# A change to a kernel

A Trainium2 kernel in raw Bass. Each change is traced through the code before it is run; then its result is given, and at the end why.

## The inputs

The reference program's inputs, by name, type and shape:

~~~text
x: float32 [6250, 128]
src: int32 [100000]
dst: int32 [100000]
edge_attr_16: float32 [100000, 16]
L0_gnn_Wq: float32 [128, 128]
L0_gnn_Wk: float32 [128, 128]
L0_gnn_Wv: float32 [128, 128]
L0_gnn_W0: float32 [128, 128]
L0_gnn_ln1_g: float32 [128]
L0_gnn_ln1_b: float32 [128]
L0_gnn_fc1_w: float32 [128, 512]
L0_gnn_fc1_b: float32 [512]
L0_gnn_fc2_w: float32 [512, 128]
L0_gnn_fc2_b: float32 [128]
L0_gnn_ln2_g: float32 [128]
L0_gnn_ln2_b: float32 [128]
L1_gnn_req_emb: float32 [1, 16]
L1_gnn_W1f: float32 [160, 128]
L1_gnn_b1f: float32 [128]
L1_gnn_W2f: float32 [128, 128]
L1_gnn_b2f: float32 [128]
L1_gnn_W1b: float32 [160, 128]
L1_gnn_b1b: float32 [128]
L1_gnn_W2b: float32 [128, 128]
L1_gnn_b2b: float32 [128]
L1_gnn_Wu: float32 [128, 128]
L1_gnn_bu: float32 [128]
L1_gnn_eps: float32 [1]
~~~

## The kernel

This version passes the check below. Parts that the changes do not touch are left out, as marked.

~~~python
from contextlib import ExitStack
import concourse.bass as bass
from concourse import mybir
F32 = mybir.dt.float32
BF16 = mybir.dt.bfloat16
I32 = mybir.dt.int32
ALU = mybir.AluOpType
ACT = mybir.ActivationFunctionType
AX_X = mybir.AxisListType.X
ds = bass.ds
P = 128
N = 6250
D = 128
E = 100000
H = 8
DH = D // H
FF = 512
FC = FF // P
EA = 16
HALF = E // 2
EPS = 1e-5
BIG = 1e30
AW = DH + 1
RW = H * AW
QKV = 3 * D
W = P
G = 14
CH = G * P
NW = N + W
PIECES = ((0, 4), (4, 3), (7, 4), (11, 3))
NP_ = len(PIECES)
PVA = 7
HW = H * G
RING = 4
TE = 112
NB0 = -(-E // CH)
ALL0 = (NB0 + 1) * CH
DB = CH + 2
DC = G + 2
LEAD = 2 * RING
ITERS0 = -(-(NB0 + N // W - LEAD) // RING)
assert RING * ITERS0 + LEAD + 4 <= TE <= P
BLK = -(-HALF // CH)
NB = 2 * BLK
# ... lines 45 to 47 left out
SKIP = NB * CH - (BASE1 + HALF)
HEAD1 = HALF - (CH - SKIP)
END1 = NB * CH
TF = 6
# ... lines 52 to 54 left out
EG = 7
KE = EG * EA
KR = KE - EA
EN = EG * D
NE = G // EG
MAGIC = 1.5 * 2 ** 23
FAR = 1e5
BASE = 8
LATE = 3 + 2 * (EG - 1)
EP, EQ = 80, 625
PT, PG = 49, 7
PGROUPS = PT // PG
PN = P * PT
FULL = N // PT
LAST = N - FULL * PT
assert PT == PG * PGROUPS and FULL == P - 1
WHOLE = 112
TAB = PN + W
def gnn_kernel(nc, x, src, dst, ea, wq, wk, wv, w0, ln1g, ln1b, fc1w, fc1b, fc2w, fc2b, ln2g, ln2b,
               req, w1f, b1f, w2f, b2f, w1b, b1b, w2b, b2b, wu, bu, eps, out):
    with ExitStack() as ctx:
        def dram(name, shape, dt):
            return nc.dram_tensor(name, shape, dt, kind="Internal").ap()
        def sb(name, shape, dt=F32):
            return ctx.enter_context(nc.sbuf_tensor(name, shape, dt))
        def sem(name):
            return ctx.enter_context(nc.semaphore(name))
# ... lines 82 to 91 left out
        xs = sb("xs", [P, PT * D])
        nodes = sb("nodes", [P, NW])
        identw = sb("identw", [P, 2 * P])
        ident = identw[:, 0:P]
        iota_row = sb("iota_row", [P, P])
        iota_col = sb("iota_col", [P, 1])
        ones = sb("ones", [P, P])
        w0_sb = sb("w0_sb", [P, D])
        fc1_sb = sb("fc1_sb", [P, FF])
        fc2_sb = sb("fc2_sb", [P, FC, D])
# ... lines 102 to 104 left out
        g2_rows = sb("g2_rows", [P, D])
        b2_row = sb("b2_row", [1, D])
# ... lines 107 to 122 left out
        ARENA = 32864
        arena = sb("arena", [P, ARENA])
        top = [0]
        def carve(n, start=None):
            if start is not None:
                top[0] = start
            a = arena[:, top[0]:top[0] + n]
            top[0] += n
            assert top[0] <= ARENA, top[0]
            return a
# ... lines 133 to 168 left out
        KVR = 3
# ... lines 170 to 176 left out
        FW = 2304
# ... lines 178 to 204 left out
        def node_buf(n):
            a = xs[:, used[0]:used[0] + n]
            used[0] += n
            assert used[0] <= PT * D
            return a
        xw = node_buf(RING * D)
# ... lines 211 to 214 left out
        h1Tr = node_buf(W)
        ffT = node_buf(FC * W)
        tq = node_buf(D)
        s3 = node_buf(D)
        x1 = node_buf(D)
        x1T = node_buf(W)
        sh = node_buf(RING * W)
# ... lines 222 to 224 left out
        mv = [node_buf(2) for _ in range(3)]
        neg = [node_buf(1) for _ in range(3)]
        lnv = [node_buf(1) for _ in range(3)]
        rstd = [node_buf(1) for _ in range(3)]
# ... lines 229 to 232 left out
        ps = ctx.enter_context(nc.psum_tensor("ps", [P, 8 * 512], F32))
        def bank(b, n=1):
            return ps[:, b * 512:(b + n) * 512]
# ... lines 236 to 242 left out
        s_pre = sem("s_pre"); s_d0 = sem("s_d0"); s_arr = sem("s_arr"); s_ea = sem("s_ea");
        s_mark = sem("s_mark"); s_markf = sem("s_markf"); s_markb = sem("s_markb")
        s_tab = sem("s_tab"); s_turn = sem("s_turn"); s_tab0 = sem("s_tab0")
        s_tabo = sem("s_tabo"); s_tabi = sem("s_tabi")
        s_dv = sem("s_dv"); s_wq = sem("s_wq"); s_init = sem("s_init")
        l_ix = [sem(f"l_ix{k}") for k in range(RING)]
        l_ld = [sem(f"l_ld{k}") for k in range(RING)]
        l_db = sem("l_db")
        l_qw = [sem(f"l_qw{k}") for k in range(2)]
        l_g = [[sem(f"l_g{u}_{k}") for k in range(NP_)] for u in range(RING)]
        l_hot = sem("l_hot"); l_sq = sem("l_sq"); l_hT = sem("l_hT"); l_q = sem("l_q"); l_prod = sem("l_prod")
        l_dif = sem("l_dif"); l_penl = sem("l_penl"); l_dcr = sem("l_dcr"); l_paqc = sem("l_paqc")
        l_ml = sem("l_ml"); l_lr = sem("l_lr"); l_xy = sem("l_xy"); l_cd = sem("l_cd"); l_d = sem("l_d"); l_e = sem("l_e")
        l_pva = sem("l_pva"); l_pvb = sem("l_pvb"); l_agg = sem("l_agg"); l_cur = sem("l_cur"); l_av = sem("l_av")
        l_ra = sem("l_ra"); l_avT = sem("l_avT"); l_over = sem("l_over")
        l_xw = [sem(f"l_xw{k}") for k in range(RING)]
        l_dd = sem("l_dd"); s_move = sem("s_move"); n_xn = sem("n_xn"); n_tq = sem("n_tq"); n_emb = sem("n_emb"); n_res = sem("n_res"); n_v1 = sem("n_v1"); n_n1 = sem("n_n1")
        n_hTp = sem("n_hTp"); n_hT = sem("n_hT"); n_xT = sem("n_xT"); n_fcp = sem("n_fcp"); n_f1s = sem("n_f1s")
        n_v2 = sem("n_v2"); n_s2 = sem("n_s2"); n_s3 = sem("n_s3"); n_v3 = sem("n_v3"); n_x1 = sem("n_x1")
        n_yp = sem("n_yp"); n_ys = sem("n_ys"); n_yo = sem("n_yo"); n_yfree = sem("n_yfree")
        n_b1 = sem("n_b1"); n_b1s = sem("n_b1s"); n_fc1 = sem("n_fc1"); n_al = sem("n_al")
        m_zero = sem("m_zero"); m_y = sem("m_y")
        m_ld = [sem(f"m_ld{k}") for k in range(RING)]
        m_at = [sem(f"m_at{k}") for k in range(RING)]
        m_ix = [sem(f"m_ix{k}") for k in range(RING)]
# ... lines 268 to 276 left out
        v3 = lambda a, b: a.rearrange("p (b c) -> p b c", b=b)
# ... lines 278 to 281 left out
        def bases(eng, *pairs):
            for s_, lag in pairs:
                eng.sem_inc(s_, BASE - lag)
        def counter(eng, name, start):
            c = eng.alloc_register(name)
            eng.reg_mov(c, start)
            return c
        def passes4(eng, one_pass, n, depth=3):
            for c in range(RING):
                one_pass(c, *(c - k if c >= k else None for k in range(depth + 1)))
            with eng.Fori(0, n) as i:
                for c in range(RING):
                    one_pass(c, *(i * RING + (c + RING - k) for k in range(depth + 1)))
            for c in range(depth):
                one_pass(c, *(n * RING + (c + RING - k) if k > c else None for k in range(depth + 1)))
        def passes8(eng, one_pass, n):
            for c in range(LEAD):
                one_pass(c % RING, *(c - k if c >= k else None for k in range(9)))
            with eng.Fori(0, n) as i:
                for c in range(RING):
                    one_pass(c, *(i * RING + (c + LEAD - k) for k in range(9)))
            for c in range(8):
                one_pass(c % RING, *(n * RING + (c + LEAD - k) if k > c else None for k in range(9)))
        def linker(eng, s_):
            made = eng.alloc_register("made")
            eng.reg_mov(made, 0)
            def link(ins, apart=False):
                ins.then_inc(s_, 1)
                eng.reg_add(made, made, 1)
                if apart:
                    eng.wait_ge(s_, 1)
                eng.wait_ge(s_, made)
            return link
        @block.sync
        def _(sp):
# ... lines 317 to 330 left out
            def store_rows(i):
                u = slots[i][0]
                sp.wait_ge(s_ca, acts(i * PG + PG - 1))
                sp.wait_ge(s_cv, vecs(i * PG + PG - 1))
                sp.dma_start(by_row(kvq_tab, i * PG, PG), kvst_s[:, u, :, :]).then_inc(s_kvo[u], 16)
            entry0 = lambda chunk, f, top_: sp.value_load(tab_sb[0][0:1, ds(chunk + f * TE, 1)], min_val=0, max_val=top_)
            by_lane = lambda a: a.rearrange("(p g) -> p g", g=G)
            def load_index(chunk, r):
                off = entry0(chunk, 0, NB * CH)
                sp.dma_start(v3(idx, RING)[:, r, :], by_lane(i0[ds(off, CH)])).then_inc(l_ix[r], 16)
            def load_heads(chunk, r):
                off = entry0(chunk, 0, NB * CH)
                sp.dma_start(v3(dcol, RING)[:, r, 0:G], by_lane(d0[ds(off, CH)])).then_inc(l_ld[r], 16)
                sp.dma_start(v3(dcol, RING)[:, r, G:DC], by_lane(d0[ds(off + G, CH)])[:, 0:2]).then_inc(l_ld[r], 16)
            def load_line(chunk):
                off = entry0(chunk, 0, NB * CH)
                sp.dma_start(dstb, d0[ds(off, DB)].rearrange("(a n) -> a n", a=1).to_broadcast([P, DB])).then_inc(l_db, 16)
            def load_queries(chunk, u):
                base = entry0(chunk, 1, N)
                sp.dma_start(v3(qwin, 2)[:, u, :], kvq_tab[ds(base, W), 2 * D:QKV]).then_inc(l_qw[u], 16)
            def first_loads():
                sp.wait_ge(s_tab0, 2)
                sp.wait_ge(s_arr, 16 * 3)
                sp.wait_ge(s_d0, 48)
                for c in range(RING):
                    off = sp.value_load(tab_sb[0][0:1, ds(c, 1)], min_val=0, max_val=NB * CH)
                    sp.dma_start(v3(idx, RING)[:, c, :], by_lane(i0[ds(off, CH)])).then_inc(l_ix[c], 16)
                    if c == 0:
                        sp.dma_start(dstb, d0[ds(off, DB)].rearrange("(a n) -> a n", a=1).to_broadcast([P, DB])).then_inc(l_db, 16)
                    if c < 2:
                        sp.dma_start(v3(dcol, RING)[:, c, 0:G], by_lane(d0[ds(off, CH)])).then_inc(l_ld[c], 16)
                        sp.dma_start(v3(dcol, RING)[:, c, G:DC], by_lane(d0[ds(off + G, CH)])[:, 0:2]).then_inc(l_ld[c], 16)
# ... lines 363 to 385 left out
            def load_features(chunk, r):
                base = entry0(chunk, 2, N - W)
                sp.dma_start(v3(xw, RING)[:, r, :], x[ds(base, W), :]).then_inc(l_xw[r], 16)
                lower = entry0(chunk, 3, W)
                sp.dma_start(v3(sh, RING)[:, r, :], moves[ds(lower, P), :]).then_inc(l_xw[r], 16)
            def store_y(chunk, u):
                base = entry0(chunk, 1, N)
                sp.wait_ge(s_init, 3)
                sp.wait_ge(n_ys, turned8)
                sp.wait_ge(s_init, 3)
                sp.wait_ge(n_yo, written)
                sp.sem_inc(n_yfree, 1)
                sp.dma_start(y_tab.rearrange("(n w) d -> n (w d)", w=2)[ds(base, W), :], v3(yst, 2)[:, u, :]).then_inc(n_yo, 16)
                sp.reg_add(written, written, 16)
            def load_chunk(chunk, r):
                off = sp.value_load(tab_sb[1][0:1, ds(TF * chunk, 1)], min_val=0, max_val=NB * CH)
                rows_at = sp.value_load(tab_sb[1][0:1, ds(TF * chunk + 5, 1)], min_val=0, max_val=E - CH)
                sp.dma_start(v3(eat, RING)[:, r, :], ea[ds(rows_at, CH), :].rearrange("(p g) f -> p (g f)", g=G)).then_inc(m_at[r], 16)
                sp.dma_start(v3(idx1, RING)[:, r, :], i1[ds(off, CH)].rearrange("(p g) -> p g", g=G)).then_inc(m_ix[r], 16)
                sp.dma_start(v3(dcol1, RING)[:, r, :], d1[ds(off, CH)].rearrange("(p g) -> p g", g=G)).then_inc(m_ld[r], 16)
            def sp_edges(r, new, a_, b_, c_, e_, f_, g_, h_, k_):
                u = r % 2
                if new is not None:
# ... lines 409 to 416 left out
                    sp.wait_ge(l_hT, formed)
                    load_line(new + 3)
                    sp.wait_ge(s_arr, 16 * 3)
                    sp.wait_ge(l_ml, ended)
                    load_index(new + 4, r)
                if new is None and a_ is not None:
                    sp.wait_ge(s_tabi, 48)
                    for c in range(RING):
                        load_chunk(c, c)
                if b_ is not None:
                    sp.wait_ge(s_tab0, 3)
                    sp.wait_ge(s_move, 32)
                    if g_ is not None:
                        sp.wait_ge(l_cd, seen)
                    load_features(b_, (r + 2) % RING)
                if k_ is not None:
                    store_y(k_, u)
                for c in (ended, picked, formed, seen, turned8):
                    sp.reg_add(c, c, 1)
                sp.reg_add(asked, asked, NP_)
                if type(new) is int and new < RING:
                    late_loads(new)
                if new is not None and r == RING - 1:
                    sp.reg_add(all_i, all_i, 16)
                    sp.reg_add(all_l, all_l, 64)
# ... lines 442 to 444 left out
            def late_loads(c):
                if c == 0:
# ... lines 447 to 451 left out
                    sp.dma_start(fc1_sb[:, :], fc1w).then_inc(s_wn, 16)
                    sp.dma_start(fc2_sb[:, :, :], fc2w.rearrange("(c p) d -> p c d", p=P)).then_inc(s_wn, 16)
                if c == 1:
                    sp.wait_ge(s_tabo, 48)
                    sp.dma_start(tab_sb[1][:, :], tab1.rearrange("(a e) f -> a (e f)", a=1)).then_inc(s_tabi, 16)
                    sp.dma_start(nj[1][:, :], neg1.rearrange("(a e) -> a e", a=1).to_broadcast([P, TE])).then_inc(s_tabi, 16)
                    sp.dma_start(way_sb[:, :], ways.rearrange("(a e) f -> a (e f)", a=1).to_broadcast([P, 2 * TE])).then_inc(s_tabi, 16)
                    sp.dma_start(g2_rows[:, :], row(ln2g).to_broadcast([P, D])).then_inc(s_wn, 16)
                    sp.dma_start(b2_row[:, :], row(ln2b)).then_inc(s_wn, 16)
                    sp.dma_start(fc1b_sb[:, :], fc1b.rearrange("(c p) -> p c", p=P), allow_slow_non_contiguous=True).then_inc(s_wn, 16)
                    for k, t in enumerate((ln1g, ln1b, fc2b)):
                        sp.dma_start(ln1_cols[:, k:k + 1], t.rearrange("(p a) -> p a", a=1)).then_inc(s_wn, 16)
# ... lines 464 to 482 left out
            for r in range(RING):
                sp.wait_ge(s_init, 3)
                sp.wait_ge(l_ix[r], all_i)
                sp.wait_ge(l_ld[r], all_d if r < 2 else all_f)
            sp.wait_ge(s_init, 3)
            sp.wait_ge(l_db, all_l)
            sp.wait_ge(l_qw[0], all_e)
            sp.wait_ge(l_qw[1], all_e)
            sp.sem_inc(l_over, 1)
            sp.wait_ge(s_init, 3)
            sp.wait_ge(n_yo, written)
            sp.sem_inc(m_y, 1)
# ... lines 495 to 500 left out
            sp.sem_inc(f_dma, 32)
            def sp_msgs(r, new, a_, b_, c_):
                u = r % 2
                if new is not None:
# ... lines 505 to 526 left out
        def _(pool):
            g = nc.gpsimd
            g.memset(identw[:, :], 0.0).then_inc(s_const, 1)
            g.memset(ones[:, :], 1.0).then_inc(s_const, 1)
            pool.wait_ge(s_const, 2)
            g.affine_select(out=identw[:, :], in_=identw[:, :], compare_op=ALU.not_equal, fill=1.0, base=0,
                            pattern=[[-1, 2 * P]], channel_multiplier=1).then_inc(s_const, 1)
            g.iota(iota_row[:, :], [[1, P]], base=0, channel_multiplier=0, allow_small_or_imprecise_dtypes=True).then_inc(s_const, 1)
            g.iota(iota_col[:, :], [[0, 1]], base=0, channel_multiplier=1, allow_small_or_imprecise_dtypes=True).then_inc(s_const, 1)
            g.iota(iota_r, [[RING, 64]], base=0, channel_multiplier=0, allow_small_or_imprecise_dtypes=True).then_inc(s_const, 1)
            g.memset(fill, 0.0).then_inc(s_pool, 1)
            pool.wait_ge(s_pool, 1)
# ... lines 539 to 547 left out
            pool.dma_start(d0[1:1 + E].rearrange("(h p c) -> p h c", h=2, c=EQ), v3(dstf, 2)[0:EP]).then_inc(s_d0, 16)
            def by_edge(to, fills, halves):
                for a0, a1 in ((HALF, BASE1), (LAST1, LAST1 + SKIP), (END1, ALL1)):
                    pool.dma_start(one(to[a0:a1]), fills(a1 - a0)).then_inc(s_ea, 16)
                pool.dma_start(to[0:HALF].rearrange("(p c) -> p c", c=EQ), halves[0:EP, 0, :]).then_inc(s_ea, 16)
                full, part = divmod(HEAD1, EQ)
                pool.dma_start(to[BASE1:BASE1 + full * EQ].rearrange("(p c) -> p c", c=EQ), halves[0:full, 1, :]).then_inc(s_ea, 16)
                pool.dma_start(one(to[BASE1 + full * EQ:BASE1 + HEAD1]), halves[full:full + 1, 1, 0:part]).then_inc(s_ea, 16)
                rest = LAST1 + SKIP + EQ - part
                pool.dma_start(one(to[LAST1 + SKIP:rest]), halves[full:full + 1, 1, part:EQ]).then_inc(s_ea, 16)
                pool.dma_start(to[rest:END1].rearrange("(p c) -> p c", c=EQ), halves[full + 1:EP, 1, :]).then_inc(s_ea, 16)
# ... lines 559 to 632 left out
            def gather_edges(r):
                pool.wait_ge(l_over, 4)
                pool.wait_ge(m_ix[r], landed)
                pool.wait_ge(m_agg, slot_free)
                for k, (s0, n) in enumerate(PIECES):
                    for t in range(s0, s0 + n):
                        g.indirect_dma_start(yg_s[:, r, t, :], None, y_tab,
                                             bass.IndirectOffsetOnAxis(ap=v3(idx1, RING)[:, r, t:t + 1], axis=0)).then_inc(m_g[r][k], 16)
                pool.reg_add(slot_free, slot_free, 1)
            def gather_ring():
                for r in range(RING):
                    gather_edges(r)
                pool.reg_add(landed, landed, 16)
# ... lines 646 to 653 left out
            def load_marks(at, start, n):
                starts = dst[start:start + n * CH].rearrange("(b c) -> c b", c=CH)[0:1, :]
                act.dma_start(marki[:, at:at + n], starts, allow_slow_non_contiguous=True).then_inc(s_mark, 16)
            def load_mark(at, start):
                act.dma_start(marki[:, at:at + 1], one(dst[start:start + 1])).then_inc(s_mark, 16)
# ... lines 659 to 667 left out
            def act_first(i):
                act.wait_ge(s_xTp, i + 1)
                a.activation(v3(xT, 2)[:, i % 2, :], bank(0, 2)[:, 0:PG * P], ACT.Copy).then_inc(s_xT, 1)
# ... lines 671 to 727 left out
            def asked_from(chunk):
                return not (type(chunk) is int and chunk < 2)
            def penalties(u, r):
                act.wait_ge(l_dif, plus1)
                steps = v3(dif0, 2)[:, u, :]
                a.activation(v3(pen, RING)[:, r, :], steps, ACT.Copy, scale=-BIG)
                a.activation(v3(penl, RING)[:, r, 0:HW].rearrange("p (h g) -> p h g", h=H)[:, :, 1:G],
                             steps[:, None, 1:G].to_broadcast([P, H, G - 1]), ACT.Copy, scale=-BIG).then_inc(l_penl, 1)
                act.reg_add(plus1, plus1, 1)
            def unit(at):
                link(a.activation(lnv[at], mv[at][:, 1:2], ACT.Ln, bias=eps_ln[:, :]))
                return a.activation(rstd[at], lnv[at], ACT.Exp, scale=-0.5)
            def normalised(to, rows_, at):
                link(unit(at))
                link(a.activation(shift[at], neg[at], ACT.Identity, scale=rstd[at]))
                return a.activation(to, rows_, ACT.Identity, scale=rstd[at], bias=shift[at])
# ... lines 744 to 839 left out
            def act_rows(chunk, r, before):
                u = r % 2
                act.wait_ge(m_ld[r], landed_)
                act.wait_ge(m_hot, before)
                a.activation(dcr1, v3(dcol1, RING)[:, r, :], ACT.Identity, bias=nj[1][:, ds(chunk, 1)]).then_inc(m_dcr, 1)
                a.activation(v3(sel, 2)[:, u, :], way_sb[:, ds(chunk * 2, 2)], ACT.Copy).then_inc(m_sel, 1)
            def act_attr(u, made_):
                act.wait_ge(m_eTp, made_)
                a.activation(v3(eaT, 2)[0:KE, u, :], bank(4)[0:KE, 0:NE * P], ACT.Copy).then_inc(m_eT, 1)
            def act_relu(u, k):
                s0, n = PIECES[k]
                act.wait_ge(m_hid, mixed_)
                a.activation(yg_s[:, u, s0:s0 + n, :], yg_s[:, u, s0:s0 + n, :], ACT.Relu).then_inc(m_con, 1)
                act.reg_add(mixed_, mixed_, 1)
# ... lines 854 to 882 left out
        def _(pe):
# ... lines 884 to 889 left out
            def pe_first(i):
                pe.wait_ge(s_x[(i + 1) // 2], 16)
                if i == 0:
                    pe.wait_ge(s_xb[0], 32)
                if i == 1:
                    pe.wait_ge(s_xb[1], 16)
                if i:
                    pe.wait_ge(s_xT, i)
                for t in range(PG):
                    j = i * PG + t
                    last = tp(bank(0, 2)[:, t * P:(t + 1) * P], xs[:, j * D:(j + 1) * D], ident[:, :])
                last.then_inc(s_xTp, 1)
            def turn_table():
                pe.wait_ge(s_tab, 1)
                for f in range(2):
                    tp(bank(7)[0:1, (f + 1) * TE:(f + 2) * TE], tbe[0:TE, f:f + 1], ident[0:TE, 0:TE])
                mm(bank(7)[:, 3 * TE:4 * TE], ones[0:TE, :], diag[0:TE, :]).then_inc(s_turn, 1)
# ... lines 907 to 935 left out
            for k in range(2):
                mm(bank(2)[:, k * D:(k + 1) * D], w2u[:, k * D:(k + 1) * D], w2wu[:, 2 * D:3 * D])
            mm(bank(3)[0:2, 0:D], b2col[:, :], w2wu[:, 2 * D:3 * D]).then_inc(s_wmm, 1)
            pe.wait_ge(s_init, 3)
            pe.wait_ge(s_wcp, 4)
            n0 = pe.value_load(iters_sb[0:1, 0:1], min_val=1, max_val=ITERS0)
# ... lines 942 to 960 left out
            window = counter(pe, "pe_window", 16)
            def queries(u, k, again):
                s0, n = PIECES[k]
                if k == 0:
                    pe.wait_ge(s_init, 3)
                    pe.wait_ge(l_qw[u], window)
                    pe.wait_ge(l_hT, plus1)
                if again:
                    pe.wait_ge(l_prod, read_)
                    pe.reg_add(read_, read_, 1)
                for t in range(n):
                    last = mm(bank(k % 2)[:, t * D:(t + 1) * D], hotT_s[:, u, s0 + t, :], v3(qwin, 2)[:, u, :])
                last.then_inc(l_q, 1)
                if k == NP_ - 1:
                    pe.reg_add(plus1, plus1, 1)
                    if u:
                        pe.reg_add(window, window, 16)
            def pe_edges(r, new, a_, b_, c_, e_, f_, g_, h_, k_):
# ... lines 979 to 987 left out
                if type(new) is int and new == 6:
                    pe.wait_ge(n_fc1, 2)
                    pe.wait_ge(n_b1s, FC)
                if type(new) is int and new == 7:
                    pe.wait_ge(s_w4, 16 * LATE)
                if a_ is not None:
                    ends = ml_s[:, (r + 3) % RING, :, :]
                    pe.wait_ge(l_ml, minus1)
                    tp(left_right[0:H, 0:P], ends[:, :, G - 1], ident[:, :])
                    tp(left_right[0:H, P:2 * P], ends[:, :, 0], ident[:, :]).then_inc(l_lr, 1)
                if k_ is not None and not (type(k_) is int and k_ == 0):
                    pe.wait_ge(n_ys, minus9)
# ... lines 1000 to 1002 left out
                if k_ is not None:
                    pe.wait_ge(n_x1, minus8)
                    last = tp(bank(3)[:, W:2 * W], x1, ident[:, :])
                if g_ is not None or k_ is not None:
# ... lines 1007 to 1009 left out
                if e_ is not None:
                    pe.wait_ge(l_avT, minus4)
                    mm(seven[:, W:2 * W], aggT, w0_sb[:, :], start=True, stop=False)
                    pe.wait_ge(s_init, 3)
                    pe.wait_ge(l_xw[r], seen_x)
                    last = mm(seven[:, W:2 * W], v3(sh, RING)[:, r, :], v3(xw, RING)[:, r, :], start=False, stop=True)
# ... lines 1016 to 1030 left out
                if k_ is not None:
                    pe.wait_ge(n_xT, minus8)
                    pe.wait_ge(n_xn, minus8)
                    mm(bank(3)[:, 2 * W:4 * W], x1T, w1x[:, :]).then_inc(n_yp, 1)
                if b_ is not None:
                    pe.wait_ge(l_hot, minus2)
                    if c_ is not None:
                        pe.wait_ge(l_cur, minus3)
                    pe.wait_ge(l_pva, minus2)
                    for t in range(G):
                        if t == PVA:
                            pe.wait_ge(l_pvb, minus2)
                        last = mm(sums, hot_s[:, u, t, :], contrib_s[:, u, t * RW:(t + 1) * RW], start=(t == 0), stop=(t == G - 1))
                    last.then_inc(l_agg, 1)
                pe.wait_ge(s_init, 3)
                if h_ is not None:
                    pe.wait_ge(n_s3, minus7)
                if b_ is not None:
                    pe.wait_ge(l_d, minus2)
                if c_ is not None:
                    pe.wait_ge(l_av, minus3)
                if a_ is not None:
                    pe.wait_ge(l_xy, minus1)
                    tp(six[:, 0:H], xb[0:H, 0:P], ident[0:H, 0:H])
                    last = tp(six[:, H:2 * H], yb[0:H, 1:P + 1], ident[0:H, 0:H])
                if c_ is not None:
                    last = mm(six[0:1, 2 * H:2 * H + RW], uc[:, w:w + 1], cur_s[:, w, :])
                    if new is not None or e_ is not None:
                        pe.wait_ge(n_res, now)
                    tp(seven[:, 0:W], av, ident[:, :]).then_inc(l_ra, 1)
                if g_ is not None:
                    mm(six[:, 3 * W:4 * W], v3(sh, RING)[:, (r + 2) % RING, :], v3(xw, RING)[:, (r + 2) % RING, :], start=True, stop=False)
                    mm(six[:, 3 * W:4 * W], ones[0:1, :], b2_row[0:1, :], start=False, stop=True)
                    pe.wait_ge(n_f1s, minus6)
                    for c in range(FC):
                        mm(six[:, 2 * W:3 * W], v3(ffT, FC)[:, c, :], fc2_sb[:, c, :], start=(c == 0), stop=False)
                    last = mm(six[:, 2 * W:3 * W], h1Tr, ident[:, :], start=False, stop=True)
                if a_ is not None or c_ is not None or g_ is not None:
                    last.then_inc(l_cd, 1)
                if new is not None:
                    queries(w, 0, True)
                    queries(w, 1, True)
                for c in (now, minus1, minus2, minus3, minus4, minus6, minus7, minus8, minus9):
                    pe.reg_add(c, c, 1)
            for k in range(2):
                queries(0, k, False)
            passes8(pe, pe_edges, n0)
            mm(bank(1)[0:1, 0:1], ones[:, 0:1], ones[:, 0:1]).then_inc(l_over, 1)
            pe.wait_ge(l_over, 4)
            pe.wait_ge(s_w3, 32)
            pe.wait_ge(s_w4, 16 * LATE)
            pe.wait_ge(s_tabi, 48)
            n1 = pe.value_load(iters_sb[0:1, 1:2], min_val=1, max_val=ITERS1)
# ... lines 1084 to 1095 left out
            def attr_T(r):
                pe.wait_ge(m_at[r], landed_)
                for k in range(NE):
                    last = tp(bank(4)[0:KE, k * P:(k + 1) * P], eat_s[:, r, k * KE:(k + 1) * KE], ident[:, :])
                last.then_inc(m_eTp, 1)
            def attr(u, j, way):
                s0, n = PIECES[j]
                k, a0 = divmod(s0, EG)
                mm(bank(j)[:, 0:n * D], eaT_s[:, u, k * P:(k + 1) * P], w1blk[:, ds(way + a0 * D, n * D)]).then_inc(m_u, 1)
            def pe_msgs(r, new, a_, b_, c_):
                u = r % 2
                w = 1 - u
# ... lines 1108 to 1122 left out
                if a_ is not None:
# ... lines 1124 to 1130 left out
                    mm(to, w2u[:, 2 * D:3 * D], nodes[:, ds(base, W)], start=False, stop=False)
                    mm(to, dbu[:, :], deg[0:2, ds(base, W)], start=False, stop=True).then_inc(f_o, 1)
                if b_ is not None:
                    pe.wait_ge(f_x, prev)
                    if c_ is not None:
                        pe.wait_ge(f_out, older)
                    tp(bank(5)[:, 0:D], outT, ident[:, :]).then_inc(f_tp, 1)
                if new is not None:
                    if r == 1:
# ... lines 1140 to 1154 left out
        def _(dve):
# ... lines 1156 to 1235 left out
            for i in range(PGROUPS):
# ... lines 1237 to 1243 left out
                if i == 2:
                    dve.wait_ge(s_turn, 1)
                    v.tensor_copy(tab_sb[0][0:1, 0:2 * TE], bank(7)[0:1, TE:3 * TE]).then_inc(s_tab0, 1)
                    link(v.tensor_copy(nj[0][:, :], bank(7)[:, 3 * TE:4 * TE]))
                    ts(njc[:, :], nj[0][:, :], iota_col[:, :], None, ALU.subtract).then_inc(s_tab0, 1)
            bases(dve, (n_tq, 0), (n_v1, 0), (n_v2, 0), (n_v3, 0), (n_s3, 0))
            bases(dve, (l_hot, 0), (l_prod, 0), (l_dif, 0), (l_ml, 0), (l_xy, 0), (l_d, 0), (l_pva, 0), (l_pvb, 0), (l_av, 0))
# ... lines 1251 to 1260 left out
            dve.wait_ge(s_wq, 3)
            dve.wait_ge(s_init, 3)
            n0 = dve.value_load(iters_sb[0:1, 0:1], min_val=1, max_val=ITERS0)
            now = counter(dve, "dve_now", BASE + 1)
            minus1 = counter(dve, "dve_minus1", BASE)
            minus2 = counter(dve, "dve_minus2", BASE - 1)
            minus3 = counter(dve, "dve_minus3", BASE - 2)
            minus4 = counter(dve, "dve_minus4", BASE - 3)
            minus6 = counter(dve, "dve_minus6", BASE - 5)
            minus7 = counter(dve, "dve_minus7", BASE - 6)
            minus8 = counter(dve, "dve_minus8", BASE - 7)
            piece_ = counter(dve, "dve_piece", BASE + 1)
            landed4 = counter(dve, "dve_landed4", 16 * 4)
            landed3 = counter(dve, "dve_landed3", 16 * 3)
            landed_h = counter(dve, "dve_landed_h", 32)
            kv_s = kv.rearrange("p (u g d) -> p u g d", u=RING, g=G)
            hot_s = s_hot.rearrange("p (u g n) -> p u g n", u=2, g=G)
            contrib_s = contrib.rearrange("p (u g h w) -> p u g h w", u=2, g=G, h=H)
            dcol_s, dcr_s, paq_s = v3(dcol, RING), v3(dcr, 2), v3(paq, RING)
            pen_s, penl_s, sco_s, ml_s, fac_s, cur_s = v3(pen, RING), v3(penl, RING), v3(sco, RING), v3(ml, RING), v3(fac, RING), v3(cur, 2)
            scan, stt = v.tensor_tensor_scan, v.scalar_tensor_tensor
            byh = lambda t: t.rearrange("p (h g) -> p h g", h=H)
            def steps(u, r):
                dve.wait_ge(s_init, 3)
                dve.wait_ge(l_ld[r], landed_h)
                tt(v3(dif0, 2)[:, u, :], dcol_s[:, r, 1:DC], dcol_s[:, r, 0:DC - 1], ALU.subtract).then_inc(l_dif, 1)
                if r == RING - 1:
                    dve.reg_add(landed_h, landed_h, 32)
            def scores(r, k):
                s0, n = PIECES[k]
                keys = kv_s[:, r, s0:s0 + n, 0:D]
                dve.wait_ge(l_g[r][k], landed4 if n == 4 else landed3)
                dve.wait_ge(l_q, piece_)
                tt(keys, v3(bank(k % 2)[:, 0:n * D], n), keys, ALU.mult).then_inc(l_prod, 1)
                dve.wait_ge(l_prod, piece_)
                done = v.tensor_reduce(sco_s[:, r, :].rearrange("p (h g) -> p g h", h=H)[:, s0:s0 + n, :],
                                       keys.rearrange("p g (h w) -> p g h w", h=H), AX_X, ALU.add)
                if k == NP_ - 1:
                    link(done)
                dve.reg_add(piece_, piece_, 1)
            def local_max(r):
                fl, pl = mx[0], penl_s[:, r, :]
                dve.wait_ge(l_penl, now)
                link(scan(fl, pl[:, 0:HW], sco_s[:, r, :], -BIG, op0=ALU.add, op1=ALU.max))
                scan(ml_s[:, r, ::-1], pl[:, HW:0:-1], fl[:, ::-1], -BIG, op0=ALU.add, op1=ALU.max).then_inc(l_ml, 1)
            def across(r):
                pa, qa = paq_s[0:H, r, 0:P], paq_s[0:H, r, P:2 * P]
                dve.wait_ge(l_lr, minus1)
                dve.wait_ge(n_res, minus1)
                link(v.tensor_copy(xb[0:H, 0:1], xb[0:H, P:P + 1]))
                scan(xb[0:H, 1:P + 1], pa, bank(4)[0:H, 0:P], xb[0:H, 0:1], op0=ALU.add, op1=ALU.max)
                scan(yb[0:H, 0:P][:, ::-1], qa[:, ::-1], bank(4)[0:H, P:2 * P][:, ::-1], -BIG, op0=ALU.add, op1=ALU.max).then_inc(l_xy, 1)
            def differences(r):
                pl, pn, sc, mb = penl_s[:, r, :], pen_s[:, r, :], sco_s[:, r, :], ml_s[:, r, :]
                m1, m2 = mx[1], mx[2]
                left, right = bank(6)[:, 0:H], bank(6)[:, H:2 * H]
                dve.wait_ge(l_cd, minus2)
                link(stt(byh(mb)[:, :, 0], left, pn[:, 0:1], byh(mb)[:, :, 0], ALU.add, ALU.max))
                link(scan(m1, pl[:, 0:HW], mb, -BIG, op0=ALU.add, op1=ALU.max))
                link(stt(byh(m1)[:, :, G - 1], right, pn[:, G:G + 1], byh(m1)[:, :, G - 1], ALU.add, ALU.max))
                link(scan(m2[:, ::-1], pl[:, HW:0:-1], m1[:, ::-1], -BIG, op0=ALU.add, op1=ALU.max))
                tt(dif, sc, m2, ALU.subtract)
                stt(dcar[0:1, :], left[0:1, :], pn[0:1, 0:1], byh(m2)[0:1, :, 0], ALU.add, ALU.subtract).then_inc(l_d, 1)
            def averages(u, r, c_):
                sums = cur_s[:, u, :].rearrange("p (h w) -> p h w", h=H)
                dve.wait_ge(l_cur, minus3)
                if not (type(c_) is int and c_ == 0):
                    dve.wait_ge(l_ra, minus4)
                    dve.wait_ge(l_cd, minus2)
                    link(stt(ctmp[0:1, :].rearrange("p (h w) -> p h w", h=H), bank(6)[0:1, 2 * H:2 * H + RW].rearrange("p (h w) -> p h w", h=H),
                             hot_s[0:1, u, 0, 0:1], fac_s[0:1, r, :, None].to_broadcast([1, H, AW]), ALU.mult, ALU.mult))
                    link(tt(cur_s[0:1, u, :], cur_s[0:1, u, :], ctmp[0:1, :], ALU.add))
                link(ts(rden, sums[:, :, DH], 1e-9, None, ALU.add))
                link(v.reciprocal(rden, rden))
                tt(av.rearrange("p (h w) -> p h w", h=H), sums[:, :, 0:DH], rden[:, :, None].to_broadcast([P, H, DH]), ALU.mult).then_inc(l_av, 1)
            def masks(u):
                dve.wait_ge(l_dcr, minus2)
                tt(hot_s[:, u, :, :], columns[:, None, :].to_broadcast([P, G, P]), dcr_s[:, u, :, None].to_broadcast([P, G, P]),
                   ALU.is_equal).then_inc(l_hot, 1)
            def weighted(u, r):
                for s0, s1, done in ((0, PVA, l_pva), (PVA, G, l_pvb)):
                    tt(contrib_s[:, u, s0:s1, :, 0:DH], kv_s[:, r, s0:s1, D:2 * D].rearrange("p g (h w) -> p g h w", h=H),
                       weights.rearrange("p (g h) -> p g h", g=G)[:, s0:s1, :, None].to_broadcast([P, s1 - s0, H, DH]), ALU.mult).then_inc(done, 1)
            def moments(at, rows_):
                link(v.bn_stats(stat[at], rows_), apart=True)
                return v.bn_aggr(mv[at], stat[at])
            def dve_edges(r, new, a_, b_, c_, e_, f_, g_, h_, k_):
                u = r % 2
                if type(new) is int and new == 5:
                    dve.wait_ge(n_b1, 1)
                    dve.wait_ge(s_wn, 16 * 9)
                    ts(fc1_sb[:, :], fc1_sb[:, :], ln1_cols[:, 0:1], None, ALU.mult).then_inc(n_fc1, 1)
                    tt(ln1_cols[:, 2:3], ln1_cols[:, 2:3], ln1_cols[:, 1:2], ALU.add).then_inc(n_fc1, 1)
                if new is not None:
                    scores(r, 0)
                if b_ is not None:
                    differences((r + 2) % RING)
                if f_ is not None:
                    dve.wait_ge(n_res, minus1)
                    if not (type(f_) is int and f_ == 0):
                        dve.wait_ge(n_n1, minus6)
                    link(moments(0, v3(res, 2)[:, 1 - u, :]))
                    ts(neg[0], mv[0][:, 0:1], -1.0, None, ALU.mult).then_inc(n_v1, 1)
                if new is not None:
                    scores(r, 1)
                if h_ is not None:
                    dve.wait_ge(l_cd, minus2)
                    moments(1, bank(6)[:, 2 * W:3 * W]).then_inc(n_v2, 1)
                    dve.wait_ge(n_v2, minus7)
                    stt(tq, bank(6)[:, 2 * W:3 * W], mv[1][:, 0:1], g2_rows[:, :], ALU.subtract, ALU.mult).then_inc(n_tq, 1)
                if new is not None:
                    steps(1 - u, (r + 1) % RING)
                if b_ is not None:
                    dve.wait_ge(l_e, minus2)
                    if a_ is not None:
                        dve.wait_ge(l_lr, minus1)
                    masks(u)
                    weighted(u, (r + 2) % RING)
                if h_ is not None:
                    dve.wait_ge(n_tq, minus7)
                    dve.wait_ge(n_s2, minus7)
                    if not (type(h_) is int and h_ == 0):
                        dve.wait_ge(n_x1, minus8)
                    stt(s3, tq, rstd[1], bank(6)[:, 3 * W:4 * W], ALU.mult, ALU.add).then_inc(n_s3, 1)
                    dve.wait_ge(n_s3, minus7)
                    link(moments(2, s3))
                    ts(neg[2], mv[2][:, 0:1], -1.0, None, ALU.mult).then_inc(n_v3, 1)
                if a_ is not None:
                    across((r + 3) % RING)
                if c_ is not None:
                    averages(1 - u, (r + 1) % RING, c_)
                if new is not None:
                    scores(r, 2)
                    scores(r, 3)
                    local_max(r)
                    if r == RING - 1:
                        dve.reg_add(landed4, landed4, 16 * 4)
                        dve.reg_add(landed3, landed3, 16 * 3)
                for c in (now, minus1, minus2, minus3, minus4, minus6, minus7, minus8):
                    dve.reg_add(c, c, 1)
            steps(0, 0)
            passes8(dve, dve_edges, n0)
            v.memset(mark[:, 0:1], 0.0).then_inc(l_over, 1)
# ... lines 1404 to 1418 left out
            def dve_hot(u, formed):
                dve.wait_ge(m_dcr, formed)
                link(tt(hot1_s[:, u, :, :], columns1[:, None, :].to_broadcast([P, G, W]), dcr1[:, :, None].to_broadcast([P, G, W]),
                        ALU.is_equal))
                v.tensor_reduce(v3(hsum, 2)[:, u, :], hot1_s[:, u, :, :].rearrange("p g n -> p n g"), AX_X, ALU.add).then_inc(m_hot, 1)
            def hidden_rows(u, j):
                s0, n = PIECES[j]
                dve.wait_ge(m_g[u][j], landed4 if n == 4 else landed3)
                dve.wait_ge(m_u, block_)
                rows_ = yg_s[:, u, s0:s0 + n, :]
                tt(rows_, v3(bank(j)[:, 0:n * D], n), rows_, ALU.add).then_inc(m_hid, 1)
                dve.reg_add(block_, block_, 1)
            def dve_msgs(r, new, a_, b_, c_):
                u = r % 2
                w = 1 - u
# ... lines 1434 to 1459 left out
                if c_ is not None:
                    dve.wait_ge(f_sd, older)
                    dve.wait_ge(f_dma, stored)
                    link(v.reciprocal(norm3[3], norm3[2]))
                    ts(v3(fout, 2)[:, w, :], bank(5)[:, 0:D], norm3[1][:, 0:1], norm3[3], ALU.subtract, ALU.mult).then_inc(f_out, 1)
                    dve.reg_add(stored, stored, 16)
                for c in (last_, now, next_, prev, older):
# ... lines 1467 to 1472 left out
_INS = ['x', 'src', 'dst', 'edge_attr_16', 'L0_gnn_Wq', 'L0_gnn_Wk', 'L0_gnn_Wv', 'L0_gnn_W0', 'L0_gnn_ln1_g',
# ... lines 1474 to 1476 left out
_OUTS = [((6250, 128), 'float32')]
def kernel(**inputs):
# ... lines 1479 to 1484 left out
    for name in _INS:
        a = _np.ascontiguousarray(inputs[name])
        arrays[f"in_{name}_dram"] = a
        args.append(nc.dram_tensor(f"in_{name}_dram", a.shape, _mybir.dt.from_np(a.dtype), kind="ExternalInput").ap())
    for i, (shape, dtype) in enumerate(_OUTS):
        dt = _mybir.dt.from_np(_np.dtype(dtype))
        args.append(nc.dram_tensor(f"out_{i}_dram", shape, dt, kind="ExternalOutput").ap())
# ... lines 1492 to 1496 left out
~~~

## The check

Each version is built for the chip and then run in the instruction-level simulator with its race detector on. The run must end, and the outputs must be finite and agree with the reference within bounds. A version can fail by a data race, a semaphore race, a deadlock, NaN or inf, wrong values, a read of memory that it has not written, or a refusal by the build. The simulator fills memory that was never written with NaN and refuses most reads of bytes that still belong to an earlier tile.

## Change 1, to the kernel above

~~~diff
--- before.py
+++ after.py
@@ -252,7 +252,7 @@
         l_g = [[sem(f"l_g{u}_{k}") for k in range(NP_)] for u in range(RING)]
         l_hot = sem("l_hot"); l_sq = sem("l_sq"); l_hT = sem("l_hT"); l_q = sem("l_q"); l_prod = sem("l_prod")
         l_dif = sem("l_dif"); l_penl = sem("l_penl"); l_dcr = sem("l_dcr"); l_paqc = sem("l_paqc")
-        l_ml = sem("l_ml"); l_lr = sem("l_lr"); l_xy = sem("l_xy"); l_cd = sem("l_cd"); l_d = sem("l_d"); l_e = sem("l_e")
+        l_ml = sem("l_ml"); l_lr = sem("l_lr"); l_xy = sem("l_xy"); n_fc2 = sem("n_fc2"); l_cd = sem("l_cd"); l_d = sem("l_d"); l_e = sem("l_e")
         l_pva = sem("l_pva"); l_pvb = sem("l_pvb"); l_agg = sem("l_agg"); l_cur = sem("l_cur"); l_av = sem("l_av")
         l_ra = sem("l_ra"); l_avT = sem("l_avT"); l_over = sem("l_over")
         l_xw = [sem(f"l_xw{k}") for k in range(RING)]
@@ -426,7 +426,9 @@
                 if b_ is not None:
                     sp.wait_ge(s_tab0, 3)
                     sp.wait_ge(s_move, 32)
-                    if g_ is not None:
+                    if new is None:
+                        sp.wait_ge(n_fc2, 1 if a_ is not None else 2)
+                    elif g_ is not None:
                         sp.wait_ge(l_cd, seen)
                     load_features(b_, (r + 2) % RING)
                 if k_ is not None:
@@ -1042,8 +1044,11 @@
                             pe.wait_ge(l_pvb, minus2)
                         last = mm(sums, hot_s[:, u, t, :], contrib_s[:, u, t * RW:(t + 1) * RW], start=(t == 0), stop=(t == G - 1))
                     last.then_inc(l_agg, 1)
+                if new is not None:
+                    queries(w, 0, True)
+                drains = new is None
                 pe.wait_ge(s_init, 3)
-                if h_ is not None:
+                if h_ is not None and (a_ is not None or not drains):
                     pe.wait_ge(n_s3, minus7)
                 if b_ is not None:
                     pe.wait_ge(l_d, minus2)
@@ -1058,17 +1063,24 @@
                     if new is not None or e_ is not None:
                         pe.wait_ge(n_res, now)
                     tp(seven[:, 0:W], av, ident[:, :]).then_inc(l_ra, 1)
+                if drains and (a_ is not None or c_ is not None):
+                    last.then_inc(l_cd, 1)
                 if g_ is not None:
-                    mm(six[:, 3 * W:4 * W], v3(sh, RING)[:, (r + 2) % RING, :], v3(xw, RING)[:, (r + 2) % RING, :], start=True, stop=False)
-                    mm(six[:, 3 * W:4 * W], ones[0:1, :], b2_row[0:1, :], start=False, stop=True)
+                    to = bank(u) if drains else six
+                    if drains and h_ is not None:
+                        pe.wait_ge(s_init, 3)
+                        pe.wait_ge(n_s3, minus8)
+                    mm(to[:, 3 * W:4 * W], v3(sh, RING)[:, (r + 2) % RING, :], v3(xw, RING)[:, (r + 2) % RING, :], start=True, stop=False)
+                    mm(to[:, 3 * W:4 * W], ones[0:1, :], b2_row[0:1, :], start=False, stop=True)
                     pe.wait_ge(n_f1s, minus6)
                     for c in range(FC):
-                        mm(six[:, 2 * W:3 * W], v3(ffT, FC)[:, c, :], fc2_sb[:, c, :], start=(c == 0), stop=False)
-                    last = mm(six[:, 2 * W:3 * W], h1Tr, ident[:, :], start=False, stop=True)
-                if a_ is not None or c_ is not None or g_ is not None:
+                        mm(to[:, 2 * W:3 * W], v3(ffT, FC)[:, c, :], fc2_sb[:, c, :], start=(c == 0), stop=False)
+                    last = mm(to[:, 2 * W:3 * W], h1Tr, ident[:, :], start=False, stop=True)
+                    if drains:
+                        last.then_inc(n_fc2, 1)
+                if not drains and (a_ is not None or c_ is not None or g_ is not None):
                     last.then_inc(l_cd, 1)
                 if new is not None:
-                    queries(w, 0, True)
                     queries(w, 1, True)
                 for c in (now, minus1, minus2, minus3, minus4, minus6, minus7, minus8, minus9):
                     pe.reg_add(c, c, 1)
@@ -1270,6 +1282,7 @@
             minus7 = counter(dve, "dve_minus7", BASE - 6)
             minus8 = counter(dve, "dve_minus8", BASE - 7)
             piece_ = counter(dve, "dve_piece", BASE + 1)
+            drained = counter(dve, "dve_drained", 1)
             landed4 = counter(dve, "dve_landed4", 16 * 4)
             landed3 = counter(dve, "dve_landed3", 16 * 3)
             landed_h = counter(dve, "dve_landed_h", 32)
@@ -1351,44 +1364,73 @@
                     dve.wait_ge(s_wn, 16 * 9)
                     ts(fc1_sb[:, :], fc1_sb[:, :], ln1_cols[:, 0:1], None, ALU.mult).then_inc(n_fc1, 1)
                     tt(ln1_cols[:, 2:3], ln1_cols[:, 2:3], ln1_cols[:, 1:2], ALU.add).then_inc(n_fc1, 1)
-                if new is not None:
-                    scores(r, 0)
-                if b_ is not None:
-                    differences((r + 2) % RING)
-                if f_ is not None:
+                from_six = new is not None or a_ is not None
+                ffo = bank(6) if from_six else bank(1 - u)
+                def first_moments():
                     dve.wait_ge(n_res, minus1)
                     if not (type(f_) is int and f_ == 0):
                         dve.wait_ge(n_n1, minus6)
                     link(moments(0, v3(res, 2)[:, 1 - u, :]))
                     ts(neg[0], mv[0][:, 0:1], -1.0, None, ALU.mult).then_inc(n_v1, 1)
-                if new is not None:
-                    scores(r, 1)
-                if h_ is not None:
-                    dve.wait_ge(l_cd, minus2)
-                    moments(1, bank(6)[:, 2 * W:3 * W]).then_inc(n_v2, 1)
+                def second_centred():
+                    if from_six:
+                        dve.wait_ge(l_cd, minus2)
+                    else:
+                        dve.wait_ge(n_fc2, drained)
+                        dve.reg_add(drained, drained, 1)
+                    moments(1, ffo[:, 2 * W:3 * W]).then_inc(n_v2, 1)
                     dve.wait_ge(n_v2, minus7)
-                    stt(tq, bank(6)[:, 2 * W:3 * W], mv[1][:, 0:1], g2_rows[:, :], ALU.subtract, ALU.mult).then_inc(n_tq, 1)
-                if new is not None:
-                    steps(1 - u, (r + 1) % RING)
-                if b_ is not None:
-                    dve.wait_ge(l_e, minus2)
-                    if a_ is not None:
-                        dve.wait_ge(l_lr, minus1)
-                    masks(u)
-                    weighted(u, (r + 2) % RING)
-                if h_ is not None:
+                    stt(tq, ffo[:, 2 * W:3 * W], mv[1][:, 0:1], g2_rows[:, :], ALU.subtract, ALU.mult).then_inc(n_tq, 1)
+                def second_sum():
                     dve.wait_ge(n_tq, minus7)
                     dve.wait_ge(n_s2, minus7)
                     if not (type(h_) is int and h_ == 0):
                         dve.wait_ge(n_x1, minus8)
-                    stt(s3, tq, rstd[1], bank(6)[:, 3 * W:4 * W], ALU.mult, ALU.add).then_inc(n_s3, 1)
+                    stt(s3, tq, rstd[1], ffo[:, 3 * W:4 * W], ALU.mult, ALU.add).then_inc(n_s3, 1)
                     dve.wait_ge(n_s3, minus7)
                     link(moments(2, s3))
                     ts(neg[2], mv[2][:, 0:1], -1.0, None, ALU.mult).then_inc(n_v3, 1)
-                if a_ is not None:
-                    across((r + 3) % RING)
-                if c_ is not None:
-                    averages(1 - u, (r + 1) % RING, c_)
+                if new is None:
+                    if b_ is not None:
+                        dve.wait_ge(l_agg, minus4)
+                        if a_ is not None:
+                            dve.wait_ge(l_lr, minus1)
+                        masks(u)
+                        differences((r + 2) % RING)
+                        dve.wait_ge(l_e, minus2)
+                        weighted(u, (r + 2) % RING)
+                    if a_ is not None:
+                        across((r + 3) % RING)
+                    if h_ is not None:
+                        second_centred()
+                    if c_ is not None:
+                        averages(1 - u, (r + 1) % RING, c_)
+                    if f_ is not None:
+                        first_moments()
+                    if h_ is not None:
+                        second_sum()
+                else:
+                    scores(r, 0)
+                    if b_ is not None:
+                        differences((r + 2) % RING)
+                    if f_ is not None:
+                        first_moments()
+                    scores(r, 1)
+                    if h_ is not None:
+                        second_centred()
+                    steps(1 - u, (r + 1) % RING)
+                    if b_ is not None:
+                        dve.wait_ge(l_e, minus2)
+                        if a_ is not None:
+                            dve.wait_ge(l_lr, minus1)
+                        masks(u)
+                        weighted(u, (r + 2) % RING)
+                    if h_ is not None:
+                        second_sum()
+                    if a_ is not None:
+                        across((r + 3) % RING)
+                    if c_ is not None:
+                        averages(1 - u, (r + 1) % RING, c_)
                 if new is not None:
                     scores(r, 2)
                     scores(r, 3)
~~~

### Trace

1. The hunks, in order.
   - Hunk 1 adds semaphore `n_fc2`.
   - Hunk 2: in the drain, SP's `load_features` waits on `n_fc2` (1, then 2) where it waited on `l_cd`. It writes ring slots `xw` and `sh`.
   - Hunk 3: PE issues `queries(w, 0, True)` (bank 0) right after `l_agg`. The `n_s3` wait is skipped in drain passes without `a_`.
   - Hunk 4: in the drain, `l_cd` is raised only for `a_`/`c_`. The `g_` matmuls go to `bank(u)` and raise `n_fc2`, after a new wait on `n_s3, minus8`.
   - Hunk 5 adds DVE register `drained`, starting at 1.
   - Hunk 6 splits the DVE pass into helpers, gives the drain its own order, reads `ffo`, and adds a wait on `l_agg, minus4`.

2. Trip numbering. `passes8` gives lags 0..8 to `new, a_, b_, c_, e_, f_, g_, h_, k_`. With M = 8 + 4n passes, drain pass c (t = M + c, u = c % 2) has `a_` for c=0, `b_` for c≤1, `c_` for c≤2, `f_` for c≤4, `g_` for c≤5, `h_` for c≤6 and `k_` for c≤7. On DVE `now` is 9+t, so `minusK` means chunk t-K.

3. Does `n_fc2` count match its waits? PE raises it in c=0..5, giving 1..6. DVE waits only when `from_six` is false, so c=1..6, with `drained` = 1..6. In c=1 `h_` is chunk M-6, which was `g_` in c=0: value 1. In c=6 it is chunk M-1, `g_` in c=5: value 6. One engine raises the semaphore, it only grows, and the counts agree.

4. Do the banks agree? PE in c writes `bank(u)`; DVE in c+1 reads `bank(1 - u)` with u flipped, the same bank. In c=0 DVE has `a_`, so it reads bank 6, which pass M-1 (not draining) wrote. Producer and consumer match in every pass.

5. Are banks 0 and 1 free at c=0 and c=1? The last DVE readers are `scores(r, 2)` and `scores(r, 3)` of pass M-1. PE's own `queries(w, 0, True)` and `queries(w, 1, True)` in pass M-1 wait on `l_prod` for those pieces before overwriting the banks. Those query results for chunk M are never read. The drain's writes follow on PE, whose matmuls complete in program order as the Trainium skill's TensorE page states, and the first has `start=True`. Nothing is left reading either bank.

6. Reuse of a bank: c=2 writes bank 0, which DVE reads in c=1 (chunk M-6). `pe.wait_ge(n_s3, minus8)` at t=M+2 names chunk M-6, and `n_s3` is raised by the `stt` that reads `ffo[:, 3 * W:4 * W]`, the last reader. The same holds through c=5. After the drain `mm(bank(1)[0:1, 0:1], ...)` writes bank 1, read in c=6. Before it PE in c=7 waits `n_x1, minus8`, chunk M-1, whose `x1` needs the moments of `s3`, taken after that read. The PSUM page's bank-collision warning is therefore met: PE and DVE never hold one bank together here.

7. Bank 6 without `n_s3` in c=1 and c=2. PE writes `six[0:1, 2 * H:2 * H + RW]`. In c=1 DVE reads bank 6 in `differences` (covered by `l_d, minus2`) and in `averages` (covered by `l_av, minus3`). In c=2 only `averages` remains, under `l_av`. The pass-M read of `bank(6)[:, 3 * W:4 * W]` was covered in c=0, where `a_` keeps the old wait. No reader is exposed.

8. `l_cd` values. After pass t it was 8+t, taking base 8 (PE's `bases` line is left out; the waits fit that base). The drain now raises it in c=0..2, up to M+10. DVE waits `minus2` = M+7+c: `differences` in c≤1, `averages` in c≤2, at most M+9. `second_centred` uses it only in c=0. `last` at the increment is the `c_` matmul into `six`, issued after the `a_` transposes. SP no longer waits on it in the drain. Whether ACT waits on it cannot be told: `act_edges` is left out.

9. SP slots. In c=0 `load_features` overwrites slot 2, last read by the `g_` matmul of pass M, the first trip with `n_fc2`; c=1 likewise needs 2. The increment sits on the later `h1Tr` matmul, so both `sh` and `xw` have been read. PE's pass M needs only `l_xw` of chunk M-4, loaded in pass M-2, so SP and PE form no cycle.

10. Does the moved `queries(w, 0, True)` deadlock? It waits `l_prod` for piece 2 of chunk t, which DVE does after `averages`. DVE's waits before that point are `l_cd, minus2` and `l_ra, minus4` (PE pass t-1), `l_lr` (earlier in PE pass t), `l_cur, minus3` and `l_q`. None lies behind the moved call. Afterwards PE waits `l_d`, `l_av`, `l_xy` and `n_s3` of pass t, all issued by DVE before `scores(r, 2)`. The call order of `queries` is kept, so `read_`, `plus1` and `window` still match.

11. Its `l_hT` wait concerns chunk t+1. SP loads `load_line(new + 3)` into the one `dstb` after `l_hT, formed`, which suggests that chunk t+2 is formed in pass t. The start of `formed` is not printed, but on that lookahead chunk t+1 needs nothing from the later part of PE pass t.

12. `masks(u)` now precedes the `l_e` wait. It overwrites `hot_s[:, u]`, read by PE in pass t-2 for chunk t-4; `dve.wait_ge(l_agg, minus4)` names that chunk. `averages` of pass t-1 read that slot on DVE itself, in an `stt` that `link` waits for. `weighted` overwrites `contrib_s[:, u]`, which the same wait covers, and `dcr_s` is guarded by `l_dcr, minus2` inside `masks`.

13. DVE drain order against PE. In c=0 `second_sum` is now last, while PE waits `n_s3, minus7` before its `six` writes. DVE before it needs `l_lr` (early in PE pass M), `l_cd` and `l_ra` of pass M-1, and `n_res, minus1`. No wait points past PE's stop.

14. DVE drain order against ACT. DVE formerly raised `n_v1` and `n_v2` before waiting for `l_e`; now it waits `l_e`, then raises `n_v2`, waits `l_cur`, and raises `n_v1`. If ACT's pass put the normalisation for `n_v1` ahead of its `l_e` or `l_cur` work, the two would block each other. `act_edges` is left out, so this is open. `l_e` follows `l_d`, which DVE still raises before that wait, so an ACT order that follows `l_d` directly works. PE uses the normalised rows only as chunk t-6, so late `n_v1` does not stall PE in the same pass.

15. Remaining operands: `bn_stats` and `stt` read one PSUM tensor each, with SBUF for the others; `stt(s3, tq, rstd[1], ffo...)` keeps its single PSUM tensor. Writes go to SBUF. One semaphore and one register are added; their totals cannot be formed from the printed lines.

16. Weighing: every printed wait names the right chunk, bank and count. The riskiest new access is the `g_` matmul into `bank(u)`, closed by `pe.wait_ge(n_s3, minus8)` and, at the first trips, by the `l_prod` waits in `queries`. The residual risk is a hang from ACT's unseen order in the drain. A pass is expected.

Verdict before the run: it passes the check (chance of passing: 70 in 100).

### Result

The version passed the check. It also gave the right result on a Trainium2 chip.

## Why change 1 passed

A near version failed with a data race:

~~~text
RaceCondition: Single-core race (core 0)
WRITE(xs) without proper synchronization with prior op READ(xs) which is PE instruction #2932, but this WRITE is only synchronized with PE instructions through #2930. The current op is SDMA packets on HWDGE queue of SP (qSPDynamicHW) engines 0,1,2,3,4,5,6,7,8,9,10,11,12,13,14,15 (#508 on engine 0).
Prior Instruction I-6939 :  PE Matmult wait:S[n_s3]>=R[PE_pe_minus8] out=[dt.float32@ps_set+384:[[4096, 128], [1, 128]]] in=[dt.float32@xs_set+256:[[6272, 128], [1, 128]], dt.float32@xs_set+2560:[[6272, 128], [1, 128]]] start_tensor_calc=True stop_tensor_calc=False tile_size=(128, 128) tile_position=(0, 0) 
[cut]
~~~

From that version to this one:

~~~diff
--- before.py
+++ after.py
@@ -427,5 +427,7 @@
                     sp.wait_ge(s_tab0, 3)
                     sp.wait_ge(s_move, 32)
-                    if g_ is not None:
+                    if new is None:
+                        sp.wait_ge(n_fc2, 1 if a_ is not None else 2)
+                    elif g_ is not None:
                         sp.wait_ge(l_cd, seen)
                     load_features(b_, (r + 2) % RING)
~~~

The place most easily broken is the drain reload of a ring slot. Change 1 raises `l_cd` in a drain pass before the feed-forward matmuls, under `if drains and (a_ is not None or c_ is not None):`. So `l_cd` no longer says that the `g_` matmul has read `v3(sh, RING)[:, (r + 2) % RING, :]` and `v3(xw, RING)[:, (r + 2) % RING, :]`, the slot that SP's `load_features(b_, (r + 2) % RING)` refills in the same pass.

The near version still waited on `l_cd, seen`. Its message names an SP-queue DMA writing `xs`, ordered only through PE #2930, against matmul #2932. That matmul waits `n_s3>=PE_pe_minus8`, a wait printed only for the drain, and writes `ps_set+384`, which is `3 * W` in bank 0. Reading `xs_set+256`, likely `xw` slot 2, fits drain pass 0.

Here `sp.wait_ge(n_fc2, 1 if a_ is not None else 2)` holds the load until the later `h1Tr` matmul completes. PE completes matmuls in program order, as the Trainium skill's TensorE page states, so the slot has been read. Before the change the drain's `l_cd` sat after these matmuls and gave that order. The rule is from the code and the message: a semaphore covers only reads at or before its increment.

The trace in hindsight. Step 9 decided it: it found slot 2 in pass M and saw that the `n_fc2` increment follows both reads; the near version's race is the one that step closes. Step 10 is false in "DVE's waits before that point are": the printed pass also has `l_e, minus2`, `l_dcr, minus2`, `n_s2, minus7`, `n_x1, minus8`, `n_n1, minus6`, `n_res, minus1` and the `l_g` and `l_ld` waits before `scores(r, 2)`. Those on ACT could matter to its hang argument. Step 13's list of what DVE needs before `n_s3` in drain pass 0 is short in the same way: the printed pass also waits `l_agg, minus4`, `l_dcr, minus2`, `l_e, minus2`, `l_cur, minus3`, `n_n1, minus6`, `n_s2, minus7` and `n_x1, minus8`.

Steps 8, 10, 11 and 12 rest on unprinted starting values (`l_cd` and `l_agg` bases, `read_`, `plus1`, `formed`); steps 13 and 14 rest on ACT's left-out order. The pass settles the hang doubts of 10, 13 and 14 in the simulator, and the chip run gave the right result too.

To carry over. When a semaphore's increment is moved ahead of some matmuls, list every wait on that semaphore, and check that a DMA refilling those matmuls' operands now waits on an increment placed after their last read.
